# A change to a kernel

A Trainium2 kernel in raw Bass. Each change is traced through the code before it is run; then its result is given, and at the end why.

## The inputs

The reference program's inputs, by name, type and shape:

~~~text
x: float32 [2, 2048, 512]
ctx_1024: float32 [2, 154, 512]
mask_Bx1xSxS2_ff0: float32 [2, 1, 2048, 154]
L0_xattn_wq: float32 [512, 16, 32]
L0_xattn_wk: float32 [512, 16, 32]
L0_xattn_wv: float32 [512, 16, 32]
L0_xattn_wo: float32 [16, 32, 512]
L0_ffn_weight: float32 [512, 512]
L0_ffn_bias: float32 [512]
L0_ffn_so_conv_w: float32 [128, 4]
L0_ffn_so_conv_b: float32 [128]
L0_ffn_so_gamma: float32 [128]
L0_ffn_so_beta: float32 [128]
L0_ffn_so_lin_w: float32 [512, 128]
L0_ffn_so_lin_b: float32 [512]
L0_ffn_si_conv_w: float32 [128, 4]
L0_ffn_si_conv_b: float32 [128]
L0_ffn_si_gamma: float32 [128]
L0_ffn_si_beta: float32 [128]
L0_ffn_si_lin_w: float32 [512, 128]
L0_ffn_si_lin_b: float32 [512]
L1_xattn_W_Q: float32 [512, 512]
L1_xattn_b_Q: float32 [512]
L1_xattn_W_K: float32 [512, 512]
L1_xattn_b_K: float32 [512]
L1_xattn_W_V: float32 [512, 512]
L1_xattn_b_V: float32 [512]
L1_xattn_W_O: float32 [512, 512]
L1_xattn_b_O: float32 [512]
L1_ffn_gate_w: float32 [8, 512]
L1_ffn_w_gate: float32 [8, 256, 512]
L1_ffn_w_up: float32 [8, 256, 512]
L1_ffn_w_down: float32 [8, 512, 256]
~~~

## The kernel

This version passes the check below. Parts that the changes do not touch are left out, as marked.

~~~python
from contextlib import ExitStack
import concourse.bass as bass
from concourse import mybir
F32 = mybir.dt.float32
F32R = mybir.dt.float32r
I32 = mybir.dt.int32
U32 = mybir.dt.uint32
ACT = mybir.ActivationFunctionType
ALU = mybir.AluOpType
AX = mybir.AxisListType
P = 128
D = 512
C = D // P
B = 2
S = 2048
N = B * S
TILES = N // P
GT = 4
GW = GT * P
GROUPS = TILES // GT
GPB = GROUPS // B
H = 16
DH = D // H
QUADS = H // 4
KEYS = 154
KA = 128
KB = 32
KB0 = KEYS - KB
DUP = KA - KB0
QK = 4 * (KA + KB)
EPS = 1e-5
K_TOP = 32
E = 8
I = 256
SLOT_TILES = TILES + E - 1
GONE = -3.0e38
ATT = dict(a_bn=4, a_mv=4, a_ve=1, a_rs=1, a_xn=4, a_tp=4, a_te=4, a_qh=4, qm_done=24, qm_free=24, a_red=20, a_mx=1,
# ... lines 38 to 44 stand in the diff
            si_cw, si_cb, si_g, si_be, si_lw, si_lb, wq1, bq1, wk1, bk1, wv1, bv1, wo1, bo1, gate_w, w_in, w_down, out):
    xs_dram = nc.dram_tensor("sorted_tokens", (SLOT_TILES * P, D), F32, kind="Internal").ap()
    ys_dram = nc.dram_tensor("sorted_outputs", (SLOT_TILES * P, D), F32, kind="Internal").ap()
    x_tiles = x.rearrange("b (t p) d -> p (b t) d", p=P)
    out_tiles = out.rearrange("b (t p) d -> p (b t) d", p=P)
    top = ExitStack()
    with top:
        sems = {}
        def sem(name):
            if name not in sems:
                sems[name] = top.enter_context(nc.semaphore(name))
            return sems[name]
        def at(table, name, group, k):
            return group * table[name] + k
        def scope():
            stack = ExitStack()
            def sb(name, shape, dt=F32):
                return stack.enter_context(nc.sbuf_tensor(name, shape, dt))
            return stack, sb
        bank = [top.enter_context(nc.psum_tensor(f"bank{i}", [P, D], F32)) for i in range(8)]
        def sb(name, shape, dt=F32):
            return top.enter_context(nc.sbuf_tensor(name, shape, dt))
        xr = sb("x_res", [P, TILES, D])
        ident = sb("ident", [P, P])
        zero = sb("zero", [P, C])
        zero_row = sb("zero_row", [P, D])
        bn = sb("bn", [P, GT, 6])
        mv = sb("mv", [P, GT, 2])
        ve = sb("ve", [P, GT])
        expo = sb("expo", [P, TILES])
        rs = sb("rs", [P, GT])
        bn_o = sb("bn_o", [P, GT, 6])
        mv_o = sb("mv_o", [P, GT, 2])
        mv_all = sb("mv_all", [P, TILES, 2])
        rs_all = sb("rs_all", [P, TILES])
        ve_all = sb("ve_all", [P, TILES])
        eps_c = sb("eps_c", [P, TILES])
        att, sb = scope()
        wq = sb("wq", [P, C, D])
# ... lines 84 to 99 left out
        xn = work.enter_context(nc.sbuf_tensor("xn", [P, GT, D], F32))
        xnT = work.enter_context(nc.sbuf_tensor("xnT", [P, C, GW], F32))
        qh = work.enter_context(nc.sbuf_tensor("qh", [P, C, GW], F32R))
        ql = work.enter_context(nc.sbuf_tensor("ql", [P, C, GW], F32R))
        lent = ExitStack()
        rc = lent.enter_context(nc.sbuf_tensor("rc", [P, GW], F32))
        rch = lent.enter_context(nc.sbuf_tensor("rch", [P, GW], F32R))
        rcl = lent.enter_context(nc.sbuf_tensor("rcl", [P, GW], F32R))
        lent.close()
        pr = work.enter_context(nc.sbuf_tensor("probs", [P, 10, GW], F32))
        attnT = xn
        mtmp = work.enter_context(nc.sbuf_tensor("mtmp", [P, 2, D], F32))
        mk_t = work.enter_context(nc.sbuf_tensor("mk_t", [P, GT, KEYS], F32))
        mk_a = work.enter_context(nc.sbuf_tensor("mk_a", [P, GW], F32))
        mk_b = work.enter_context(nc.sbuf_tensor("mk_b", [P, GW], F32))
        work.close()
        ctx_sb = work.enter_context(nc.sbuf_tensor("ctxT", [P, B, C, KEYS], F32))
        ctx_b = work.enter_context(nc.sbuf_tensor("ctx_b", [P, B, C, P], F32))
        wk = work.enter_context(nc.sbuf_tensor("wk", [P, C, D], F32))
        wv = work.enter_context(nc.sbuf_tensor("wv", [P, C, D], F32))
        bk = work.enter_context(nc.sbuf_tensor("bk", [P, C], F32))
        bks = work.enter_context(nc.sbuf_tensor("bks", [P, C], F32))
        bv = work.enter_context(nc.sbuf_tensor("bv", [P, D], F32))
        kf = work.enter_context(nc.sbuf_tensor("kf", [P, 2, KEYS], F32))
        work.close()
        att.close()
        ffn, sb = scope()
        xc = [sb("xc_so", [P, N]), sb("xc_si", [P, N])]
        gst = sb("gst", [P, 2, GROUPS, 6])
        gmv = sb("gmv", [P, 2, 2])
        gve = sb("gve", [P, 2])
        grs = sb("grs", [P, 2])
        gsc = sb("gsc", [P, 2])
        gbi = sb("gbi", [P, 2])
        gtm = sb("gtm", [P, 2])
        cw = sb("cw", [P, 2, 4])
        cb = sb("cb", [P, 2])
        gam = sb("gam", [P, 2])
        bet = sb("bet", [P, 2])
# ... lines 139 to 149 stand in the diff
        fnm = sb("fnm", [P, 2])
        fsum = sb("fsum", [P, 2])
        frc = sb("frc", [P, 2])
        selv = sb("selv", [P, 2, D])
        fxs = sb("fxs", [P, D])
        fxsT = sb("fxsT", [P, D])
        ftmp = sb("ftmp", [P, 2, D])
        fsm = sb("fsm", [P, 2, D])
        sxT = [fxT, sb("sxT", [P, C, GW])]
        ffn.close()
        moe, sb = scope()
        w_in_sb = sb("w_in", [P, E * C * 2 * I])
        w_dn_sb = sb("w_down", [P, E * 2 * D])
        gw = sb("gate_w", [P, C, E])
        mxn = sb("mxn", [P, GT, D])
        mxT = sb("mxT", [P, GT, D])
        below = sb("below", [P, TILES, E])
        cand = sb("cand", [P, TILES, E])
        cmp = sb("cmp", [P, SLOT_TILES, E - 1])
        tiles_f = sb("tiles_f", [P, E])
        start = sb("start", [P, E + 1])
        lgt = sb("lgt", [P, TILES, E])
        top_v = sb("top_v", [P, TILES])
        selx = sb("selx", [P, TILES])
        iota_e = sb("iota_e", [P, E])
        onehot = sb("onehot", [P, TILES, E])
        tri = sb("tri", [P, P])
        ones = sb("ones", [P, P])
        rank = sb("rank", [P, TILES, E])
        cnt = sb("cnt", [P, 2, TILES, E])
        own = sb("own", [P, TILES, E])
        tot = sb("tot", [P, E])
        toti = sb("toti", [P, E], I32)
        prod = sb("prod", [P, TILES, E])
        posf = sb("posf", [P, TILES])
        posi = sb("posi", [P, TILES], I32)
        slot_i = sb("slot_i", [P, SLOT_TILES])
        slot_e = sb("slot_e", [P, SLOT_TILES])
        slot_ei = sb("slot_ei", [P, SLOT_TILES], I32)
# ... lines 189 to 201 left out
        def pipelined(eng, layer, ahead, body):
            ahead(0, 0)
            with eng.Fori(0, GPB - 1) as i:
                body(i, 0, i + 1, 0)
            body(GPB - 1, 0, GPB, 1)
            with eng.Fori(0, GPB - 1) as i:
# ... lines 208 to 246 left out
        def hold(eng, name, value):
            eng.wait_ge(sem(name), value)
            eng.sem_inc(sem("held"), 1)
        def pool_att(pool, layer):
            def rstd(g, b):
                G = layer * GROUPS + g
                pool.wait_ge(sem("a_mv"), at(ATT, "a_mv", G, GT))
                pool.tensor_tensor(ve[:], mv[:, :, 1], eps_c[:, 0:GT], ALU.add).then_inc(sem("a_ve"), 1)
                pool.wait_ge(sem("a_ve"), at(ATT, "a_ve", G, 1))
                pool.tensor_tensor(rs[:], ve[:], expo[:, 0:GT], ALU.pow).then_inc(sem("a_rs"), 1)
                if layer == 1:
                    hold(pool, "a_xn", at(ATT, "a_xn", G, GT))
                    xg = xr[:, bass.ds(g * GT, GT), :]
                    pool.tensor_tensor(xg, xg, bo[:].unsqueeze(1).broadcast_to([P, GT, D]), ALU.add)\
                        .then_inc(sem("a_xb"), 1)
            def body(g, b, n, bn_):
                if n is not None:
# ... lines 264 to 267 left out
        def leave(eng, phase, last, value):
            eng.wait_ge(sem(last), value)
# ... lines 270 to 295 left out
        def act_kv(act, layer):
            scale = float(DH) ** -0.5
            if layer == 1:
                act.wait_ge(sem("bias_in"), 64)
                act.activation(bks[:], bk[:], ACT.Copy, scale=scale).then_inc(sem("bks"), 1)
                act.wait_ge(sem("bks"), 1)
            act.wait_ge(sem("zeroed"), layer * 7 + 7)
            for u in range(B * QUADS):
                bias = bks[:, u % QUADS:u % QUADS + 1] if layer == 1 else 0.0
# ... lines 305 to 307 left out
                act.activation(kf[:, u % 2, :], bank[u % 2][:, 0:KEYS], ACT.Identity, scale=scale, bias=bias)\
                    .then_inc(sem("kT_free"), 1)
                act.wait_ge(sem("kT_free"), U + 3)
                for rows, part, cols in diagonal(u):
                    hi = act.activation(kh[rows, u // QUADS, u % QUADS, cols], kf[rows, u % 2, part], ACT.Copy)
                hi.then_inc(sem("k_hi"), 1)
            act.sem_inc(sem("kv_over"), 1)
        def dve_kv(dve, layer):
# ... lines 316 to 326 left out
            for u in range(B * QUADS):
                U = layer * B * QUADS + u
                dve.wait_ge(sem("k_hi"), U + 1)
                for rows, part, cols in diagonal(u):
                    lo = dve.tensor_tensor(kl[rows, u // QUADS, u % QUADS, cols], kf[rows, u % 2, part],
                                           kh[rows, u // QUADS, u % QUADS, cols], ALU.subtract)
                lo.then_inc(sem("k_split"), 1)
            for b in range(B):
# ... lines 335 to 337 left out
                else:
                    dve.tensor_tensor(va[:, b, :], bank[4][:], bv[:], ALU.add).then_inc(sem("v_free"), 1)
                dve.wait_ge(sem("v_done"), layer * 4 + 2 * b + 2)
                for j in range(4):
                    rows = slice(KB * j, KB * j + KB)
                    dst = vb[rows, b, :, KB * j:KB * j + KB]
                    src = bank[5][rows, :].rearrange("p (q n) -> p q n", q=QUADS)[:, :, KB * j:KB * j + KB]
                    if layer == 0:
                        cp = dve.tensor_copy(dst, src)
                    else:
                        cp = dve.tensor_tensor(dst, src, bv[rows, :].rearrange("p (q n) -> p q n", q=QUADS)
                                               [:, :, KB * j:KB * j + KB], ALU.add)
# ... lines 350 to 367 left out
        def pe_att(pe, layer):
# ... lines 369 to 457 left out
            def project(g, n):
                G = layer * GROUPS + g
                for t in range(GT):
                    if t == 1 and n is not None:
# ... lines 462 to 475 left out
            def body(g, b, n, bn_):
# ... lines 477 to 479 left out
                if n is not None:
                    turn(n)
                for q in range(2):
                    if n is not None:
                        queries(n, q)
                    scores(g, b, q + 2)
                    if n is not None:
                        shifts(n, bn_, q)
                    values(g, b, q + 1)
                if n is not None:
                    queries(n, 2)
                values(g, b, 3)
                if n is not None:
# ... lines 493 to 498 left out
        def act_att(act, layer):
            def feature_major(g):
                G = layer * GROUPS + g
                for t in range(GT):
                    act.wait_ge(sem("a_tp"), at(ATT, "a_tp", G, t + 1))
                    act.activation(xnT[:, :, P * t:P * t + P], bank[t % 2][:].rearrange("p (c n) -> p c n", c=C),
                                   ACT.Copy).then_inc(sem("a_te"), 1)
            def high_queries(g, q):
                G = layer * GROUPS + g
                act.wait_ge(sem("qm_done"), at(ATT, "qm_done", G, 6 * q + 1))
                bias = bq[:, q:q + 1] if layer == 1 else zero[:, q:q + 1]
                act.activation(qh[:, q, :], qm(6 * q)[:], ACT.Identity, bias=bias).then_inc(sem("a_qh"), 1)
            def high_shift(g):
                G = layer * GROUPS + g
                act.wait_ge(sem("a_mt"), at(ATT, "a_mt", G, 1))
                act.activation(neg_max[0:H, :], bank[7][0:H, :], ACT.Copy, scale=-1.0).then_inc(sem("a_mh"), 1)
            def exps(g, q):
                G = layer * GROUPS + g
                for j in range(5):
                    u = 5 * q + j
                    slot = u % 10
                    if layer == 0:
                        act.wait_ge(sem("a_sm"), at(ATT, "a_sm", G, u + 3))
                        act.activation(pr[:, slot, :], pr[:, slot, :], ACT.Exp).then_inc(sem("p_done"), 1)
                    else:
                        act.wait_ge(sem("sc_done"), at(ATT, "sc_done", G, u + 1))
                        act.wait_ge(sem("pv_done"), at(ATT, "pv_done", G, q + 1))
                        act.activation(pr[:, slot, :], bank[4 + u % 2][:], ACT.Exp).then_inc(sem("p_done"), 1)
            def take_values(g, q):
                G = layer * GROUPS + g
                act.wait_ge(sem("pv_done"), at(ATT, "pv_done", G, q + 3))
                act.activation(attnT[:, q, :], bank[6][:], ACT.Copy).then_inc(sem("a_raw"), 1)
# ... lines 531 to 535 left out
            def body(g, b, n, bn_):
# ... lines 537 to 539 left out
                if n is not None:
                    feature_major(n)
                take_values(g, 0)
                for q in range(2):
                    if n is not None:
# ... lines 545 to 547 left out
                if n is not None:
# ... lines 549 to 551 left out
                act.activation(rch[:], rc[:], ACT.Copy).then_inc(sem("a_rh"), 1)
                if n is not None:
# ... lines 554 to 556 left out
        def dve_att(dve, layer):
            def stats(g):
# ... lines 559 to 563 left out
                for t in range(GT):
                    hold(dve, "a_bn", at(ATT, "a_bn", G, t + 1))
                    dve.bn_aggr(mv[:, t, :], bn[:, t, :]).then_inc(sem("a_mv"), 1)
            def normalise(g):
                G = layer * GROUPS + g
                hold(dve, "a_rs", at(ATT, "a_rs", G, 1))
                for t in range(GT):
                    dve.tensor_scalar(xn[:, t, :], tile_of(xr, g, t), mv[:, t, 0:1], rs[:, t:t + 1],
                                      ALU.subtract, ALU.mult).then_inc(sem("a_xn"), 1)
            def low_queries(g, q):
                G = layer * GROUPS + g
                dve.wait_ge(sem("a_qh"), at(ATT, "a_qh", G, q + 1))
                bias = bq[:, q:q + 1] if layer == 1 else zero[:, q:q + 1]
                dve.scalar_tensor_tensor(ql[:, q, :], qm(6 * q)[:], bias, qh[:, q, :], ALU.add, ALU.subtract)\
                    .then_inc(sem("qm_free"), 1)
            def maxima(g, q):
# ... lines 580 to 582 left out
                for t in range(GT + 1):
                    u = 6 * q + 1 + t
                    dve.wait_ge(sem("qm_done"), at(ATT, "qm_done", G, u + 1))
                    if t < GT:
                        dims, args = "p (h k) -> p h k", dict(h=4)
                        dst = mx[:, t, 4 * q:4 * q + 4]
                        mk = mk_t[:, t, 0:KA].unsqueeze(1).broadcast_to([P, 4, KA])
                    else:
                        dims, args = "p (t h k) -> p t h k", dict(t=GT, h=4)
                        dst = mxb[:, :, 4 * q:4 * q + 4]
                        mk = mk_t[:, :, KB0:KEYS].unsqueeze(2).broadcast_to([P, GT, 4, KB])
                    src = qm(u)[:].rearrange(dims, **args)
                    if layer == 0:
# ... lines 596 to 598 left out
                        dve.tensor_tensor(tmp, src, mk, ALU.add).then_inc(sem("qm_free"), 1)
                        dve.wait_ge(sem("qm_free"), at(ATT, "qm_free", G, u + 5))
                        dve.tensor_reduce(dst, tmp, AX.X, ALU.max).then_inc(sem("a_red"), 1)
                    else:
                        dve.tensor_reduce(dst, src, AX.X, ALU.max).then_inc(sem("qm_free"), 1)
# ... lines 604 to 611 left out
            def low_shift(g):
                G = layer * GROUPS + g
                dve.wait_ge(sem("a_mh"), at(ATT, "a_mh", G, 1))
                dve.scalar_tensor_tensor(neg_max[32:32 + H, :], bank[7][0:H, :], -1.0, neg_max[0:H, :],
                                         ALU.mult, ALU.subtract).then_inc(sem("a_ml"), 1)
            def add_mask(g, q):
# ... lines 618 to 623 left out
                for j in range(5):
                    u = 5 * q + j
                    dve.wait_ge(sem("sc_done"), at(ATT, "sc_done", G, u + 1))
                    dve.tensor_tensor(pr[:, u % 10, :], bank[4 + u % 2][:], (mk_a if j < 4 else mk_b)[:], ALU.add)\
# ... lines 628 to 639 left out
            def body(g, b, n, bn_):
# ... lines 641 to 643 left out
                if n is not None:
                    stats(n)
                    normalise(n)
                for q in range(2):
                    if n is not None:
                        low_queries(n, q)
                    add_mask(g, q + 2)
                    if n is not None:
                        maxima(n, q)
                if n is not None:
# ... lines 654 to 656 left out
                if n is not None:
                    maxima(n, 2)
                dve.wait_ge(sem("a_rh"), at(ATT, "a_rh", G, 1))
                dve.tensor_tensor(rcl[:], rc[:], rch[:], ALU.subtract).then_inc(sem("a_rl"), 1)
                if n is not None:
# ... lines 662 to 670 left out
                for t in range(GT):
                    dve.wait_ge(sem("o_done"), at(ATT, "o_done", G, t + 1))
                    dve.tensor_tensor(tile_of(xr, g, t), bank[t % 2][:], tile_of(xr, g, t), ALU.add)\
                        .then_inc(sem("o_free"), 1)
                    if t == 0 and n is not None:
                        low_shift(n)
                    if t >= 1:
                        hold(dve, "o_free", at(ATT, "o_free", G, t + 6))
                        dve.bn_stats(bn_o[:, t - 1, :], tile_of(xr, g, t - 1)).then_inc(sem("o_bn"), 1)
                hold(dve, "o_free", at(ATT, "o_free", G, GT + 6))
                dve.bn_stats(bn_o[:, GT - 1, :], tile_of(xr, g, GT - 1)).then_inc(sem("o_bn"), 1)
                for t in range(GT):
                    hold(dve, "o_bn", at(ATT, "o_bn", G, t + 1))
                    dve.bn_aggr(mv_o[:, t, :], bn_o[:, t, :]).then_inc(sem("o_mv"), 1)
                hold(dve, "o_mv", at(ATT, "o_mv", G, GT))
                dve.tensor_copy(mv_all[:, bass.ds(g * GT, GT), :], mv_o[:]).then_inc(sem("kept"), 1)
            pipelined(dve, layer, ahead, body)
        def pool_all_rstd(pool, layer):
            pool.wait_ge(sem("kept"), (layer + 1) * GROUPS)
            pool.tensor_tensor(ve_all[:], mv_all[:, :, 1], eps_c[:], ALU.add).then_inc(sem("all_ve"), 1)
            pool.wait_ge(sem("all_ve"), layer + 1)
            pool.tensor_tensor(rs_all[:], ve_all[:], expo[:], ALU.pow).then_inc(sem("all_rs"), 1)
        def doubled(eng, ahead, body):
            ahead(0, 0)
            with eng.Fori(0, GROUPS // 2 - 1) as i:
# ... lines 696 to 702 left out
        def dve_stats(dve):
            def normalise(g, par):
                for t in range(GT):
                    hold(dve, "t_tp", at(STAT, "t_tp", g, t + 1))
                    dve.tensor_scalar(fxn[:, t, :], tile_of(xr, g, t), mv_all[:, bass.ds(g * GT + t, 1), 0],
                                      rs_all[:, bass.ds(g * GT + t, 1)], ALU.subtract, ALU.mult)\
                        .then_inc(sem("t_xn"), 1)
            def convolve(g, par):
                hold(dve, "t_te", at(STAT, "t_te", g, 2 * GT))
                hold(dve, "t_cp", at(STAT, "t_cp", g, 2))
                hold(dve, "t_gs", at(STAT, "t_gs", g, 2))
                for c in range(C):
                    for n in range(2):
                        src = sxT[par][:, c, :]
                        if c == 0:
                            dve.tensor_scalar(ge[:, n, :], src, cw[:, n, c:c + 1], cb[:, n:n + 1], ALU.mult, ALU.add)\
                                .then_inc(sem("t_xc"), 1)
                        else:
                            hold(dve, "t_xc", at(STAT, "t_xc", g, 2 * c + n - 1))
                            dve.scalar_tensor_tensor(ge[:, n, :], src, cw[:, n, c:c + 1], ge[:, n, :], ALU.mult,
                                                     ALU.add).then_inc(sem("t_xc"), 1)
                for n in range(2):
                    hold(dve, "t_xc", at(STAT, "t_xc", g, 7 + n))
                    dve.bn_stats(gst[:, n, bass.ds(g, 1), :].rearrange("p a s -> p (a s)"), ge[:, n, :])\
# ... lines 727 to 729 left out
        def pe_stats_group(pe, g):
            for t in range(GT):
                pe.wait_ge(sem("t_xn"), at(STAT, "t_xn", g, t + 1))
                pe.wait_ge(sem("t_te"), at(STAT, "t_te", g, t + 1))
                for c in range(C):
                    mm = pe.transpose(bank[t][:, P * c:P * c + P], fxn[:, t, c::C], ident[:])
                mm.then_inc(sem("t_tp"), 1)
        def act_stats(act):
            def feature_major(g, par):
                for t in range(GT):
                    act.wait_ge(sem("t_tp"), at(STAT, "t_tp", g, t + 5))
                    act.activation(sxT[par][:, :, P * t:P * t + P], bank[t][:].rearrange("p (c n) -> p c n", c=C),
                                   ACT.Copy).then_inc(sem("t_te"), 1)
            def keep(g, par):
                for n in range(2):
                    act.wait_ge(sem("t_xc"), at(STAT, "t_xc", g, 7 + n))
                    act.activation(xc[n][:, bass.ds(g * GW, GW)], ge[:, n, :], ACT.Copy).then_inc(sem("t_cp"), 1)
            doubled(act, feature_major, keep)
        def dve_batch_norm(dve):
            dve.wait_ge(sem("t_gs"), 2 + 2 * GROUPS)
            for n in range(2):
                dve.bn_aggr(gmv[:, n, :], gst[:, n, :, :].rearrange("p g s -> p (g s)")).then_inc(sem("b_mv"), 1)
            dve.wait_ge(sem("b_rs"), 1)
            dve.tensor_tensor(gsc[:], grs[:], gam[:], ALU.mult).then_inc(sem("b_sc"), 1)
            dve.wait_ge(sem("b_sc"), 1)
            dve.tensor_tensor(gtm[:], gmv[:, :, 0], gsc[:], ALU.mult).then_inc(sem("b_sc"), 1)
            dve.wait_ge(sem("b_sc"), 2)
            dve.tensor_tensor(gbi[:], bet[:], gtm[:], ALU.subtract).then_inc(sem("b_sc"), 1)
        def pool_batch_norm(pool):
            pool.wait_ge(sem("b_mv"), 2)
            pool.tensor_tensor(gve[:], gmv[:, :, 1], eps_c[:, 0:2], ALU.add).then_inc(sem("b_ve"), 1)
            pool.wait_ge(sem("b_ve"), 1)
            pool.tensor_tensor(grs[:], gve[:], expo[:, 0:2], ALU.pow).then_inc(sem("b_rs"), 1)
        def pool_ffn_group(pool, g):
            hold(pool, "f_xn", at(FFN, "f_xn", g, GT))
            xg = xr[:, bass.ds(g * GT, GT), :]
            pool.tensor_tensor(xg, xg, bf[:].unsqueeze(1).broadcast_to([P, GT, D]), ALU.add).then_inc(sem("f_xb"), 1)
            pool.wait_ge(sem("f_xb"), at(FFN, "f_xb", g, 1))
            for t in range(GT):
# ... lines 769 to 783 stand in the diff
                    mm = pe.matmul(bank[4 + t % 2][:], fxT[:, c, P * t:P * t + P], wf[:, c, :], start=(c == 0),
                                   stop=(c == C - 1))
                mm.then_inc(sem("full_done"), 1)
            def sparse(t):
                pe.wait_ge(sem("f_xs"), at(FFN, "f_xs", g, t + 1 + GT))
                pe.wait_ge(sem("f_te"), at(FFN, "f_te", g, GT + t + 1))
                for c in range(C):
                    mm = pe.transpose(bank[t % 2][:, P * c:P * c + P], fxs[:, c::C], ident[:])
                mm.then_inc(sem("f_tp"), 1)
                pe.wait_ge(sem("f_te"), at(FFN, "f_te", g, GT + t + 3))
                pe.wait_ge(sem("f_sum"), at(FFN, "f_sum", g, t + 1))
                for c in range(C):
# ... lines 796 to 802 stand in the diff
                for c in range(C):
                    mm = pe.transpose(bank[t % 2][:, P * c:P * c + P], fxn[:, t, c::C], ident[:])
                mm.then_inc(sem("f_tp"), 1)
            pe.wait_ge(sem("f_te"), at(FFN, "f_te", g, GT + 2))
# ... lines 807 to 818 stand in the diff
                    .then_inc(sem("f_te"), 1)
            for t in range(GT):
# ... lines 821 to 830 stand in the diff
                    hold(dve, "f_xs", at(FFN, "f_xs", g, t + 1))
                    dve.tensor_scalar(fxn[:, t, :], tile_of(xr, g, t), mv_all[:, bass.ds(g * GT + t, 1), 0],
                                      rs_all[:, bass.ds(g * GT + t, 1)], ALU.subtract, ALU.mult)\
                        .then_inc(sem("f_xn"), 1)
            def combine(g, t):
                dve.wait_ge(sem("full_free"), at(FFN, "full_free", g, t + 3))
                dve.wait_ge(sem("in_done"), at(FFN, "in_done", g, t + 1))
                dve.wait_ge(sem("f_x"), at(FFN, "f_x", g, t + 1))
                dve.tensor_tensor(fsm[:, t % 2, :], bank[6 + t % 2][:], ftmp[:, t % 2, :], ALU.add)\
                    .then_inc(sem("f_sum"), 1)
            def top(g, t, earlier):
                last = [0, 0]
                def then(n, ins):
# ... lines 844 to 875 stand in the diff
                dve.wait_ge(sem("f_sel"), at(FFN, "f_sel", g, 2 * t + 1))
                dve.wait_ge(sem("f_tp"), at(FFN, "f_tp", g, GT + t))
                dve.scalar_tensor_tensor(fxs[:], selv[:, 1, :], frc[:, 1:2], fxn[:, t, :], ALU.mult, ALU.mult)\
                    .then_inc(sem("f_xs"), 1)
                dve.wait_ge(sem("f_rc"), at(FFN, "f_rc", g, 2 * t + 2))
                dve.wait_ge(sem("f_sel"), at(FFN, "f_sel", g, 2 * t + 2))
                dve.wait_ge(sem("full_done"), at(FFN, "full_done", g, t + 1))
                dve.scalar_tensor_tensor(ftmp[:, t % 2, :], bank[4 + t % 2][:], frc[:, 0:1], selv[:, 0, :],
                                         ALU.mult, ALU.mult).then_inc(sem("full_free"), 1)
            def group(g, before):
                steps[0] = 0
                normalise(g)
                top(g, 0, before)
                for t in range(1, GT):
                    top(g, t, (g, t - 1))
            steps = [0]
            group(0, None)
            with dve.Fori(1, GROUPS) as g:
                group(g, (g - 1, GT - 1))
            combine(GROUPS - 1, GT - 1)
        def sp_experts(sp):
            sp.wait_ge(sem("att1_over"), 5)
            sp.dma_start(gw[:], gate_w.rearrange("(p c) e -> p c e", c=C)).then_inc(sem("gate_in"), 16)
            for e in range(E):
                sp.dma_start(w_in_sb[:, e * C * D:(e + 1) * C * D],
                             w_in[e].rearrange("(p c) n -> p (c n)", c=C)).then_inc(sem("w_in"), 16)
                sp.dma_start(w_dn_sb[:, e * 2 * D:(e + 1) * 2 * D].rearrange("p (i n) -> p i n", i=2),
                             w_down[e].rearrange("(i p) n -> p i n", p=P)).then_inc(sem("w_in"), 16)
            for r in range(4):
                sp.wait_ge(sem(f"scattered{r}"), 16 * TILES // 4)
            def load(k, j):
                sp.dma_start(tx[:, j, :], xs_dram[bass.ds(k * P, P), :]).then_inc(sem(f"tx_in{j}"), 16)
            def store(k, j):
                sp.wait_ge(sem("e_yo"), k + 3)
                sp.dma_start(ys_dram[bass.ds(k * P, P), :], yo[:, j, :]).then_inc(sem(f"ys_out{j}"), 16)
            for k in range(4):
                if k >= 2:
                    sp.wait_ge(sem("tx_used"), k - 1)
                load(k, k % 2)
            store(0, 0)
            with sp.Fori(2, SLOT_TILES // 2) as i:
# ... lines 917 to 928 left out
        def dve_gate_apply(dve, g):
            for t in range(GT):
                hold(dve, "g_tp", at(GATE, "g_tp", g, t + 1))
                dve.tensor_scalar(mxn[:, t, :], tile_of(xr, g, t), mv_all[:, bass.ds(g * GT + t, 1), 0],
                                  rs_all[:, bass.ds(g * GT + t, 1)], ALU.subtract, ALU.mult).then_inc(sem("g_xn"), 1)
        def dve_gate_keep(dve, g):
            hold(dve, "g_lg", at(GATE, "g_lg", g, 2))
            dve.tensor_copy(lgt[:, bass.ds(g * GT, GT), :], bank[4][:, 0:GT * E].rearrange("p (t e) -> p t e", e=E))\
                .then_inc(sem("g_cp"), 1)
        def dve_gate(dve):
            dve.wait_ge(sem("all_rs"), 2)
            dve_gate_apply(dve, 0)
            with dve.Fori(1, GROUPS) as g:
# ... lines 942 to 962 left out
        def act_gate_group(act, g):
            for t in range(GT):
# ... lines 965 to 967 left out
                act.activation(mxT[:, t, :], bank[t][:], ACT.Copy).then_inc(sem("g_te"), 1)
# ... lines 969 to 981 left out
        def dve_sort(dve):
# ... lines 983 to 992 left out
            then(dve.scalar_tensor_tensor(cand[:], below[:], float(E), over(iota_e[:], TILES), ALU.mult, ALU.add))
# ... lines 994 to 999 left out
            src = 0
            shift = 1
            while shift < TILES:
                then(dve.tensor_copy(cnt[:, 1 - src, 0:shift, :], cnt[:, src, 0:shift, :]))
                then(dve.tensor_tensor(cnt[:, 1 - src, shift:, :], cnt[:, src, shift:, :],
                                       cnt[:, src, 0:TILES - shift, :], ALU.add))
                src = 1 - src
                shift *= 2
            then(dve.tensor_scalar(tot[:], cnt[:, src, TILES - 1, :], float(P - 1), None, ALU.add))
# ... lines 1009 to 1012 left out
            for e in range(E):
                then(dve.tensor_tensor(start[:, e + 1:e + 2], start[:, e:e + 1], tiles_f[:, e:e + 1], ALU.add))
            then(dve.tensor_tensor(cmp[:], bc(slot_i[:], E - 1), over(start[:, 1:E], SLOT_TILES), ALU.is_ge))
            then(dve.tensor_reduce(slot_e[:], cmp[:], AX.X, ALU.add))
            dve.tensor_copy(slot_ei[:], slot_e[:]).then_inc(sem("slot_expert"), 1)
            then(dve.tensor_tensor(prod[:], cnt[:, src, :, :], own[:], ALU.subtract))
            then(dve.tensor_tensor(rank[:], bank[0][:, 0:TILES * E].rearrange("p (t e) -> p t e", e=E), prod[:],
                                   ALU.add))
            then(dve.scalar_tensor_tensor(prod[:], over(start[:, 0:E], TILES), float(P), rank[:], ALU.mult, ALU.add))
            then(dve.tensor_tensor(rank[:], prod[:], onehot[:], ALU.mult))
            then(dve.tensor_reduce(posf[:], rank[:], AX.X, ALU.add))
            dve.tensor_copy(posi[:], posf[:]).then_inc(sem("places"), 1)
            dve.wait_ge(sem("s_exp"), 1)
            then(dve.tensor_scalar(rwe[:], rwe[:], 1.0, None, ALU.add))
            then(dve.reciprocal(rw[:], rwe[:]))
            then(dve.tensor_tensor(srs[:], rs_all[:], rw[:], ALU.mult))
            for t in range(TILES):
                if t >= 4:
                    dve.wait_ge(sem(f"scattered{t % 4}"), 16 * (t // 4))
                dve.tensor_scalar(xs[:, t % 4, :], xr[:, t, :], mv_all[:, t, 0:1], srs[:, t:t + 1], ALU.subtract,
# ... lines 1033 to 1045 left out
        def pe_experts(pe):
# ... lines 1047 to 1079 left out
            with pe.Fori(0, (SLOT_TILES - 3) // 2) as i:
# ... lines 1081 to 1088 left out
            last = SLOT_TILES - 1
            into(last - 1, 1)
            turn_h(last - 2, 0)
            turn(last, 0, last // 2)
            down(last - 2, 0)
            into(last, 0)
            turn_h(last - 1, 1)
            down(last - 1, 1)
            turn_h(last, 0)
            down(last, 0)
        def act_experts(act):
# ... lines 1100 to 1102 left out
            with act.Fori(0, SLOT_TILES // 2) as i:
# ... lines 1104 to 1106 left out
        def dve_experts(dve):
# ... lines 1108 to 1128 left out
            with dve.Fori(0, (SLOT_TILES - 3) // 2) as i:
                step(2 * i, 0)
                step(2 * i + 1, 1)
            last = SLOT_TILES - 1
            step(last - 2, 0)
            product_turned(last - 1, 1)
            product(last, 0)
            outputs(last - 1, 1)
            product_turned(last, 0)
            outputs(last, 0)
# ... lines 1139 to 1149 left out
        def dve_final(dve):
            for t in range(TILES):
                dve.wait_ge(sem(f"gathered{t % 3}"), 16 * (t // 3 + 1))
                dve.tensor_tensor(xr[:, t, :], xr[:, t, :], yg[:, t % 3, :], ALU.add).then_inc(sem("final"), 1)
        @block.sync
        def _(sp):
# ... lines 1156 to 1195 left out
            with sp.Fori(1, GPB) as i:
                load_x(i + 1)
                load_masks(0, i)
            with sp.Fori(0, GPB - 1) as i:
# ... lines 1200 to 1204 left out
            for n, (a, b_, g_, be_, l_, lb_) in enumerate([(so_cw, so_cb, so_g, so_be, so_lw, so_lb),
# ... lines 1206 to 1208 left out
                sp.dma_start(gam[:, n:n + 1], g_.rearrange("(p a) -> p a", a=1)).then_inc(sem("ffn_in"), 16)
                sp.dma_start(bet[:, n:n + 1], be_.rearrange("(p a) -> p a", a=1)).then_inc(sem("ffn_in"), 16)
                sp.dma_start(lw[:, n, :], l_).then_inc(sem("ffn_in"), 16)
                sp.dma_start(lb[:, n, :], lb_.partition_broadcast(P)).then_inc(sem("ffn_in"), 16)
            sp.dma_start(wf[:], w_ffn.rearrange("(p c) n -> p c n", c=C)).then_inc(sem("ffn_in"), 16)
            sp.dma_start(bf[:], b_ffn.partition_broadcast(P)).then_inc(sem("ffn_in"), 16)
            sp.sem_inc(sem("ffn_over"), 1)
            load_weights(1)
            sp.sem_inc(sem("att1_over"), 1)
            sp_experts(sp)
        @block.gpsimd
        def _(pool):
            pool_constants(pool)
            pool_att_setup(pool, 0)
            enter_groups(pool, 0)
            pool_att(pool, 0)
            leave(pool, "att0_over", "a_rs", 8)
            pool_all_rstd(pool, 0)
            pool_batch_norm(pool)
            with pool.Fori(0, GROUPS) as g:
                pool_ffn_group(pool, g)
            leave(pool, "ffn_over", "f_x", 2 + 8 * 4)
            pool_att_setup(pool, 1)
            enter_groups(pool, 1)
            pool_att(pool, 1)
            leave(pool, "att1_over", "a_xb", 8)
            pool_all_rstd(pool, 1)
            pool.wait_ge(sem("att1_over"), 5)
            pool_sort(pool)
            pool_scatter(pool)
            pool_gather(pool)
        @block.tensor
        def _(pe):
            pe_kv(pe, 0)
            pe_att_start(pe, 0)
            pe_att(pe, 0)
            leave(pe, "att0_over", "o_done", GROUPS * GT)
            pe.sem_inc(sem("t_tp"), 4)
            pe.wait_ge(sem("att0_over"), 5)
# ... lines 1248 to 1255 stand in the diff
            pe_att_start(pe, 1)
            pe_att(pe, 1)
            leave(pe, "att1_over", "o_done", 2 * GROUPS * GT)
            pe.wait_ge(sem("att1_over"), 5)
            pe.sem_inc(sem("g_tp"), 4)
            pe.sem_inc(sem("g_lg"), 1)
            pe.wait_ge(sem("gate_in"), 16)
            with pe.Fori(0, GROUPS) as g:
                pe_gate_group(pe, g)
            pe_sort(pe)
            pe_experts(pe)
        @block.scalar
        def _(act):
            act.sem_inc(sem("kT_free"), 2)
            act.sem_inc(sem("a_te"), 2)
            act_kv(act, 0)
            enter_groups(act, 0)
            act_att(act, 0)
            leave(act, "att0_over", "a_rh", GROUPS)
            act.sem_inc(sem("t_te"), 4)
            act.sem_inc(sem("t_cp"), 2)
# ... lines 1277 to 1287 stand in the diff
            enter_groups(act, 1)
            act_att(act, 1)
            leave(act, "att1_over", "a_rh", 2 * GROUPS)
            act.sem_inc(sem("g_te"), 4)
            act.wait_ge(sem("att1_over"), 5)
            with act.Fori(0, GROUPS) as g:
                act_gate_group(act, g)
            act.wait_ge(sem("s_top"), 1)
            act.activation(rwe[:], top_v[:], ACT.Exp, scale=-1.0).then_inc(sem("s_exp"), 1)
            act_experts(act)
        @block.vector
        def _(dve):
            dve.sem_inc(sem("k_split"), 2)
            dve.sem_inc(sem("v_free"), 2)
            dve.sem_inc(sem("qm_free"), 4)
            dve.sem_inc(sem("o_free"), 6)
            dve.sem_inc(sem("a_raw"), 1)
            dve.sem_inc(sem("mask_t_free"), 1)
            dve.sem_inc(sem("a_sm"), 2)
            dve.sem_inc(sem("a_red"), 2)
            dve.sem_inc(sem("a_at"), 1)
            dve.sem_inc(sem("mask_free"), 1)
            dve_kv(dve, 0)
            enter_groups(dve, 0)
# ... lines 1312 to 1324 stand in the diff
            leave(dve, "ffn_over", "f_sum", 2 + 8 * 4)
            dve.wait_ge(sem("ffn_over"), 5)
            dve_kv(dve, 1)
            enter_groups(dve, 1)
            dve_att(dve, 1)
            leave(dve, "att1_over", "kept", 2 * GROUPS)
            dve.sem_inc(sem("ys_out0"), 16)
            dve.sem_inc(sem("ys_out1"), 16)
            dve.sem_inc(sem("g_cp"), 1)
            dve.sem_inc(sem("e_te"), 2)
            dve.sem_inc(sem("e_hh"), 2)
            dve.sem_inc(sem("e_hT"), 2)
            dve.sem_inc(sem("e_yo"), 2)
            dve.wait_ge(sem("att1_over"), 5)
            dve_gate(dve)
            dve_sort(dve)
            dve_experts(dve)
            dve_final(dve)
_INS = ["x", "ctxT", "mask", "maskT", "wq0", "wk0", "wv0", "wo0", "w_ffn", "b_ffn", "so_cw", "so_cb", "so_g", "so_be",
        "so_lw", "so_lb", "si_cw", "si_cb", "si_g", "si_be", "si_lw", "si_lb", "wq1", "bq1", "wk1", "bk1", "wv1", "bv1",
        "wo1", "bo1", "gate_w", "w_in", "w_down"]
def kernel(**inputs):
    import numpy as _np
    import concourse.bacc as _bacc
    from concourse import mybir as _mybir
    from concourse.bass_utils import run_bass_kernel_spmd as _run
    a = {k: _np.asarray(v) for k, v in inputs.items()}
    f, t = "L0_ffn_", "L1_xattn_"
    given = dict(
        x=a["x"], ctxT=a["ctx_1024"].transpose(0, 2, 1), mask=a["mask_Bx1xSxS2_ff0"],
        maskT=a["mask_Bx1xSxS2_ff0"][:, 0].transpose(0, 2, 1),
        wq0=a["L0_xattn_wq"].reshape(D, D), wk0=a["L0_xattn_wk"].reshape(D, D), wv0=a["L0_xattn_wv"].reshape(D, D),
        wo0=a["L0_xattn_wo"].reshape(D, D), w_ffn=a[f + "weight"], b_ffn=a[f + "bias"],
        so_cw=a[f + "so_conv_w"], so_cb=a[f + "so_conv_b"], so_g=a[f + "so_gamma"], so_be=a[f + "so_beta"],
        so_lw=a[f + "so_lin_w"].T, so_lb=a[f + "so_lin_b"], si_cw=a[f + "si_conv_w"], si_cb=a[f + "si_conv_b"],
        si_g=a[f + "si_gamma"], si_be=a[f + "si_beta"], si_lw=a[f + "si_lin_w"].T, si_lb=a[f + "si_lin_b"],
        wq1=a[t + "W_Q"].T, bq1=a[t + "b_Q"].reshape(C, P).T, wk1=a[t + "W_K"].T, bk1=a[t + "b_K"].reshape(C, P).T, wv1=a[t + "W_V"].T,
        bv1=a[t + "b_V"], wo1=a[t + "W_O"].T, bo1=a[t + "b_O"], gate_w=a["L1_ffn_gate_w"].T,
        w_in=_np.concatenate([a["L1_ffn_w_gate"], a["L1_ffn_w_up"]], axis=1).transpose(0, 2, 1),
# ... lines 1364 to 1366 left out
    for name in _INS:
        v = _np.ascontiguousarray(given[name])
        arrays[f"in_{name}"] = v
        args.append(nc.dram_tensor(f"in_{name}", v.shape, _mybir.dt.from_np(v.dtype), kind="ExternalInput").ap())
    args.append(nc.dram_tensor("out_x", (B, S, D), F32, kind="ExternalOutput").ap())
# ... lines 1372 to 1374 left out
~~~

## The check

Each version is built for the chip and then run in the instruction-level simulator with its race detector on. The run must end, and the outputs must be finite and agree with the reference within bounds. A version can fail by a data race, a semaphore race, a deadlock, NaN or inf, wrong values, a read of memory that it has not written, or a refusal by the build. The simulator fills memory that was never written with NaN and refuses most reads of bytes that still belong to an earlier tile. The race detector takes semaphore waits and drains, with what follows from them, as order. Queue order serves between TensorE's matmuls and transposes, except in the row-tile case below; on another engine it does not order a compute instruction's write after an earlier compute instruction's read, whatever the distance. It also counts as data races, when nothing orders them, two engines on one PSUM bank and 32-partition quadrant, reads included; two matmuls from different row tiles of one tiling mode into one bank and quadrant; and two Pool instructions in which different Q7 cores both read or both write the same 16 partitions, the cores being counted from each operand's start partition. A wait on an engine's compute instruction covers its earlier compute instructions. Most reads of SBUF or PSUM bytes last written under another tensor's name are refused, padding included.

## Change 1, to the kernel above

~~~diff
--- before.py
+++ after.py
@@ -38,7 +38,7 @@
            a_mt=1, a_mh=1, a_ml=1, sc_done=20, a_sm=20, p_done=20, pv_done=4, a_raw=4, a_rc=1, a_rh=1, a_rl=1,
            spread=4, a_at=4, o_done=4, o_free=4, o_bn=4, o_mv=4)
 STAT = dict(t_xn=4, t_tp=4, t_te=4, t_xc=8, t_cp=2, t_gs=2)
-FFN = dict(f_xn=4, f_xb=1, f_tp=8, f_te=8, f_ge=2, lg_done=8, lg_free=8, f_top=64, f_nm=8, f_ex=8, f_rc=8, f_sel=8,
+FFN = dict(f_xn=4, f_xb=1, f_tp=8, f_te=8, f_ge=2, lg_done=8, f_top=64, f_nm=8, f_ex=8, f_rc=8, f_sel=8,
            f_xs=4, full_done=4, full_free=4, in_done=4, f_sum=4, f_x=4)
 GATE = dict(g_xn=4, g_tp=4, g_te=4, g_lg=1, g_cp=1)
 def program(nc, x, ctxT, mask, maskT, wq0, wk0, wv0, wo0, w_ffn, b_ffn, so_cw, so_cb, so_g, so_be, so_lw, so_lb,
@@ -139,11 +139,12 @@
         wf = sb("wf", [P, C, D])
         lw = sb("lw", [P, 2, D])
         lb = sb("lb", [P, 2, D])
+        lbr = sb("lbr", [P, 2, D], F32R)
+        one_r = sb("one_r", [P, P], F32R)
         bf = sb("bf", [P, D])
         fxn = sb("fxn", [P, GT, D])
         fxT = sb("fxT", [P, C, GW])
         ge = sb("ge", [P, 2, GW])
-        Lg = sb("Lg", [P, 2, D])
         Wk = sb("Wk", [P, 2, 2, D])
         ex = sb("ex", [P, 2, D])
         m8 = sb("m8", [P, 2, 8])
@@ -769,15 +770,16 @@
                 hold(pool, "f_sum", at(FFN, "f_sum", g, t + 3))
                 pool.tensor_tensor(tile_of(xr, g, t), tile_of(xr, g, t), fsm[:, t % 2, :], ALU.add)\
                     .then_inc(sem("f_x"), 1)
-        def pe_ffn_group(pe, g):
-            def logits(t):
-                for n in (1, 0):
-                    u = 2 * t + 1 - n
-                    pe.wait_ge(sem("lg_free"), at(FFN, "lg_free", g, u + 1))
-                    if t == 0:
-                        pe.wait_ge(sem("f_ge"), at(FFN, "f_ge", g, 2 - n))
-                    pe.matmul(bank[2 + u % 2][:], ge[:, n, P * t:P * t + P], lw[:, n, :], start=True, stop=True)\
-                        .then_inc(sem("lg_done"), 1)
+        def pe_logits(pe, g, t):
+            for n in (1, 0):
+                pe.wait_ge(sem("f_top"), at(FFN, "f_top", g, 16 * t + 4 - n))
+                pe.wait_ge(sem("f_ex"), at(FFN, "f_ex", g, 2 * t + 2 - n))
+                if t == 0:
+                    pe.wait_ge(sem("f_ge"), at(FFN, "f_ge", g, 2 - n))
+                pe.matmul(bank[3 - n][:], ge[:, n, P * t:P * t + P], lw[:, n, :], start=True, stop=False)
+                pe.matmul(bank[3 - n][:], one_r[0:64, :], lbr[0:64, n, :], start=False, stop=True)\
+                    .then_inc(sem("lg_done"), 1)
+        def pe_ffn_group(pe, g, following):
             def full(t):
                 pe.wait_ge(sem("full_free"), at(FFN, "full_free", g, t + 1))
                 for c in range(C):
@@ -796,7 +798,6 @@
                     mm = pe.matmul(bank[6 + t % 2][:], fxsT[:, P * c:P * c + P], wf[:, c, :], start=(c == 0),
                                    stop=(c == C - 1))
                 mm.then_inc(sem("in_done"), 1)
-            logits(0)
             for t in range(GT):
                 pe.wait_ge(sem("f_xn"), at(FFN, "f_xn", g, t + 1))
                 pe.wait_ge(sem("f_te"), at(FFN, "f_te", g, t + 1))
@@ -807,12 +808,15 @@
             for t in range(GT):
                 full(t)
                 if t + 1 < GT:
-                    logits(t + 1)
+                    pe_logits(pe, g, t + 1)
+                elif following is not None:
+                    pe_logits(pe, following, 0)
                 sparse(t)
-        def act_ffn_group(act, g):
+        def act_gelu(act, g):
             for n in (1, 0):
                 act.activation(ge[:, n, :], xc[n][:, bass.ds(g * GW, GW)], ACT.Gelu, bias=gbi[:, n:n + 1],
                                scale=gsc[:, n:n + 1]).then_inc(sem("f_ge"), 1)
+        def act_ffn_group(act, g, following):
             for t in range(GT):
                 act.wait_ge(sem("f_tp"), at(FFN, "f_tp", g, t + 1))
                 act.activation(fxT[:, :, P * t:P * t + P], bank[t % 2][:].rearrange("p (c n) -> p c n", c=C), ACT.Copy)\
@@ -821,10 +825,22 @@
                 for n in (1, 0):
                     u = 2 * t + 1 - n
                     act.wait_ge(sem("f_nm"), at(FFN, "f_nm", g, u + 1))
-                    act.activation(ex[:, n, :], Lg[:, n, :], ACT.Exp, bias=fnm[:, n:n + 1],
+                    act.wait_ge(sem("f_top"), at(FFN, "f_top", g, 16 * t + 20 - n))
+                    act.activation(ex[:, n, :], bank[3 - n][:], ACT.Exp, bias=fnm[:, n:n + 1],
                                    accum_out=fsum[:, n:n + 1]).then_inc(sem("f_ex"), 1)
+                if t == GT - 1 and following is not None:
+                    act_gelu(act, following)
                 act.wait_ge(sem("f_tp"), at(FFN, "f_tp", g, GT + t + 1))
                 act.activation(fxsT[:], bank[t % 2][:], ACT.Copy).then_inc(sem("f_te"), 1)
+        def act_bias_rows(act):
+            act.wait_ge(sem("bias_zero"), 2)
+            act.activation(lbr[0:1, :, :], lb[0:1, :, :], ACT.Copy).then_inc(sem("bias_hi"), 1)
+        def dve_bias_rows(dve):
+            dve.memset(lbr[:].bitcast(F32), 0.0).then_inc(sem("bias_zero"), 1)
+            dve.memset(one_r[:].bitcast(F32), 1.0).then_inc(sem("bias_zero"), 1)
+            dve.wait_ge(sem("bias_hi"), 1)
+            dve.tensor_tensor(lbr[32:33, :, :], lb[0:1, :, :], lbr[0:1, :, :], ALU.subtract)\
+                .then_inc(sem("bias_lo"), 1)
         def dve_ffn(dve):
             def normalise(g):
                 for t in range(GT):
@@ -844,32 +860,28 @@
                     steps[0] += 1
                     last[n] = steps[0]
                     ins.then_inc(sem("f_top"), 1)
-                for n in (1, 0):
-                    u = 2 * t + 1 - n
-                    dve.wait_ge(sem("lg_done"), at(FFN, "lg_done", g, u + 1))
-                    dve.tensor_tensor(Lg[:, n, :], bank[2 + u % 2][:], lb[:, n, :], ALU.add).then_inc(sem("lg_free"), 1)
                 for k in range(K_TOP // 8):
                     for n in (1, 0):
                         if k == 0:
-                            hold(dve, "lg_free", at(FFN, "lg_free", g, 2 * t + 4 - n))
+                            hold(dve, "lg_done", at(FFN, "lg_done", g, 2 * t + 2 - n))
                         else:
-                            hold(dve, "f_top", at(FFN, "f_top", g, last[n]))
-                        src = Lg[:, n, :] if k == 0 else Wk[:, n, 1 - k % 2, :]
+                            hold(dve, "f_top", at(FFN, "f_top", g, 16 + last[n]))
+                        src = bank[3 - n][:] if k == 0 else Wk[:, n, 1 - k % 2, :]
                         then(n, dve.max(m8[:, n, :], src))
                     for n in (1, 0):
-                        hold(dve, "f_top", at(FFN, "f_top", g, last[n]))
+                        hold(dve, "f_top", at(FFN, "f_top", g, 16 + last[n]))
                         if k == 0:
                             dve.tensor_scalar(fnm[:, n:n + 1], m8[:, n, 0:1], -1.0, None, ALU.mult)\
                                 .then_inc(sem("f_nm"), 1)
-                        src = Lg[:, n, :] if k == 0 else Wk[:, n, 1 - k % 2, :]
+                        src = bank[3 - n][:] if k == 0 else Wk[:, n, 1 - k % 2, :]
                         then(n, dve.match_replace(Wk[:, n, k % 2, :], m8[:, n, :], src, GONE))
                     if k == 2 and earlier:
                         combine(*earlier)
                 for n in (1, 0):
                     u = 2 * t + 1 - n
-                    dve.wait_ge(sem("f_ex"), at(FFN, "f_ex", g, u + 1))
+                    dve.wait_ge(sem("f_ex"), at(FFN, "f_ex", g, u + 3))
                     dve.reciprocal(frc[:, n:n + 1], fsum[:, n:n + 1]).then_inc(sem("f_rc"), 1)
-                    dve.wait_ge(sem("f_top"), at(FFN, "f_top", g, last[n]))
+                    dve.wait_ge(sem("f_top"), at(FFN, "f_top", g, 16 + last[n]))
                     dve.scalar_tensor_tensor(selv[:, n, :], Wk[:, n, 1, :], 0.9 * GONE, ex[:, n, :], ALU.is_le,
                                              ALU.mult).then_inc(sem("f_sel"), 1)
                 dve.wait_ge(sem("f_rc"), at(FFN, "f_rc", g, 2 * t + 1))
@@ -1248,8 +1260,11 @@
             pe.wait_ge(sem("ffn_in"), 14 * 16)
             with pe.Fori(0, GROUPS) as g:
                 pe_stats_group(pe, g)
-            with pe.Fori(0, GROUPS) as g:
-                pe_ffn_group(pe, g)
+            pe.wait_ge(sem("bias_lo"), 1)
+            pe_logits(pe, 0, 0)
+            with pe.Fori(0, GROUPS - 1) as g:
+                pe_ffn_group(pe, g, g + 1)
+            pe_ffn_group(pe, GROUPS - 1, None)
             leave(pe, "ffn_over", "in_done", 8 * 4)
             pe.wait_ge(sem("ffn_over"), 5)
             pe_kv(pe, 1)
@@ -1277,11 +1292,14 @@
             act.sem_inc(sem("f_te"), 2)
             act.wait_ge(sem("att0_over"), 5)
             act.wait_ge(sem("ffn_in"), 14 * 16)
+            act_bias_rows(act)
             act_stats(act)
             act.wait_ge(sem("b_sc"), 3)
             act.wait_ge(sem("t_cp"), 2 + 2 * GROUPS)
-            with act.Fori(0, GROUPS) as g:
-                act_ffn_group(act, g)
+            act_gelu(act, 0)
+            with act.Fori(0, GROUPS - 1) as g:
+                act_ffn_group(act, g, g + 1)
+            act_ffn_group(act, GROUPS - 1, None)
             leave(act, "ffn_over", "f_te", 2 + 8 * 8)
             act.wait_ge(sem("ffn_over"), 5)
             act_kv(act, 1)
@@ -1312,13 +1330,15 @@
             dve_att(dve, 0)
             leave(dve, "att0_over", "kept", GROUPS)
             dve.sem_inc(sem("t_gs"), 2)
-            dve.sem_inc(sem("lg_free"), 2)
+            dve.sem_inc(sem("f_top"), 16)
+            dve.sem_inc(sem("f_ex"), 2)
             dve.sem_inc(sem("full_free"), 2)
             dve.sem_inc(sem("f_x"), 2)
             dve.sem_inc(sem("f_xs"), 4)
             dve.sem_inc(sem("f_sum"), 2)
             dve.wait_ge(sem("att0_over"), 5)
             dve.wait_ge(sem("ffn_in"), 14 * 16)
+            dve_bias_rows(dve)
             dve_stats(dve)
             dve_batch_norm(dve)
             dve_ffn(dve)
~~~

### Trace

1. Hunks in order.
   - `FFN`: drops `lg_free`.
   - Buffers: adds `lbr` [P,2,512] F32R and `one_r` [P,128] F32R, drops `Lg`.
   - `pe_logits`: now a function of (g, t). It waits on `f_top`, `f_ex` and `f_ge`, then issues two matmuls into `bank[3 - n]` and increments `lg_done`.
   - `pe_ffn_group`: `logits(0)` goes; the next group's tile 0 is issued before `sparse(3)`.
   - ACT: `act_gelu` is split out and runs for the next group after the last exps. Exp reads PSUM and has a new `f_top` wait.
   - New `act_bias_rows` and `dve_bias_rows`, with `bias_zero`, `bias_hi`, `bias_lo`.
   - `top`: the bias add is removed, max and match_replace read the bank, and `f_top`/`f_ex` waits shift by 16 and 2.
   - Drivers: peeled loops, and initial increments `f_top` 16 and `f_ex` 2.

2. Space. Growth is 4096 + 512 − 4096 = 512 bytes per partition. The visible FFN tensors come to about 111 KiB, beside `xr` at 64 KiB and a few KiB of small tensors. That is well below 208 KiB.

3. Bias rows: who writes the bytes first? DVE memsets all of `lbr` and `one_r`, `bias_zero` = 2. ACT waits 2 and writes `lbr[0:1]`, `bias_hi` = 1. DVE waits for that and writes `lbr[32:33]` from `lb[0:1]` and `lbr[0:1]`. PE waits `bias_lo` 1, which also covers both memsets. The matmul reads rows 0 to 63, all written under these names. `lb` is loaded: six DMAs for each n plus `wf` and `bf` make 14, and both engines wait `14 * 16`. ACT waits on DVE and DVE on ACT in sequence, so there is no cycle.

4. Are these operands legal? The subtract has both SBUF inputs at partition 0, so one quadrant, and output at 32, like `low_shift`, which writes `neg_max[32:32 + H, :]` from partition 0. The bias matmul has K=64, M=128, N=512, both sides F32R, output one bank. Row 0 holds the rounded bias, row 32 the remainder, the others zero, and the stationary is ones, so every output partition gets hi + lo, which is the bias. It has `start=False` after a `start=True` fp32 matmul over the same whole bank, so the bits are set and it accumulates. The Trainium skill does not say that an fp32 and an fp32r matmul may share a group, nor forbid it; a builder refusal remains a small unknown.

5. Could the two matmuls count as different row tiles? One has K=128, the other K=64, both at row 0. The rule concerns different row tiles of one tiling mode. Only row position 0 is ever used in the 64-row mode here, and the full-array matmul is another mode. The skill has MATMULs complete in program order, so the sum is ordered.

6. `f_top` counts. Each k gives max n=1, max n=0, replace n=1, replace n=0: 4 increments, 16 a tile, 64 a group, matching the table. Tile t's k=0 replace of n is step 16t+4−n, so the semaphore value is 16+64g+16t+4−n. ACT waits `16 * t + 20 - n`: the same number. Hence exp reads the bank only after DVE's last read of it. While ACT reads bank 2, DVE may read bank 3, a different bank.

7. PE reuse of the bank at tile t+1 waits 64g+16(t+1)+4−n, the same replace step. `f_ex` starts at 2; exp (t,n) brings it to 8g+2t+4−n. PE waits 2(t+1)+2−n = 2t+4−n. Sample g=3, t=2, n=0: `f_ex` 24+6=30, produced by exp of tile 1: 24+2+4=30. For the next group, 64(g+1)+4−n equals 16+64g+48+4−n, and 8(g+1)+2−n equals 8g+6+4−n. First trip: waits of 3 and 4 on `f_top`, 1 and 2 on `f_ex`, all met by the initial increments.

8. First use of banks 2 and 3 after statistics: does ACT still read them? PE waits `f_ge`, whose Gelu follows the statistics evacuations on ACT, and a wait covers earlier instructions. That orders the write.

9. Is the initial `f_ex` increment racing with ACT's? The first exp needs `f_nm`, which comes from DVE after its `sem_inc`. The order is fixed, so no wait can be met by another increment first.

10. Removed `lg_free` hold: it waited on a DVE instruction and so covered earlier DVE work; the new hold is on `lg_done`. What does max of tile t now overwrite? `m8[:, n]`, last read by the previous tile's k=3 replace. Before each selv the code waits `16 + last[n]`, that replace, for both n. The k=0 replace writes `Wk[:, n, 0]`, last read by the same instruction. `Wk[:, n, 1]` was read by selv; the `f_sel` waits at 2t+1 and 2t+2 cover both. `fnm` rewriting follows the `f_ex` wait. `frc` and `selv` are rewritten after `f_top` waits on instructions of the current tile, which cover the old readers.

11. DVE's `f_ex` wait is now u+3 = 2t+4−n, the exact exp. `ex` and `fsum` are overwritten by exp only after `f_nm` of the new tile, later on DVE than the old selv and reciprocal.

12. Early Gelu of the next group overwrites `ge`. Have all logits matmuls read it? Both exps of tile 3 waited on `f_top` steps that needed `lg_done` of tile 3 for n=1 and n=0, and PE's earlier matmuls are covered. The first `act_gelu(0)` has the `b_sc` and `t_cp` waits before it. `f_ge` for group g ends at 2g+1 and 2g+2, as waited.

13. Deadlock. PE order near the end is full(2), logits(3), sparse(2), full(3), logits(next,0), sparse(3). Logits(next,0) needs replace k=0 and exp of tile 3 and the next Gelu. DVE reaches that replace after finishing top(2), which needs `full_done` 3 and `f_tp` from sparse(1), both earlier. ACT reaches exp(3) after sparse(2)'s transposes, and Gelu stands before its `f_tp` wait for sparse(3). combine(2) in top(3) waits sparse(2), earlier too. Then sparse(3) needs `f_xs` from top(3), whose waits are satisfied. The last group passes `None`, leaving no surplus logits or Gelu.

14. PSUM as a source of max and match_replace: VectorE reads PSUM in any dtype, with one PSUM tensor input each; `m8` is in SBUF. Exp from PSUM is ordinary for ScalarE.

15. Values. The logits carry the bias to about hi+lo accuracy, and fnm, exp and selection all read the same bank, so they are consistent.

16. Weighing: no fault follows from the printed lines. The riskiest new access is ACT's exp on a bank DVE also reads; `at(FFN, "f_top", g, 16 * t + 20 - n)` closes it. Remaining doubt is the mixed fp32/fp32r group and F32R bitcast memset at build. The forecast is a pass.

Verdict before the run: it passes the check (chance of passing: 83 in 100).

### Result

The version passed the check.

## Why change 1 passed

A near version failed with a data race:

~~~text
PsumBankConflict: PSUM bank conflict (core 0): Activation READ(bank2) and the earlier DVE READ(bank2) both use PSUM bank 2, partitions 0-31, and nothing orders them: the earlier instruction is DVE instruction #994 and engine Activation is only synchronized with DVE instructions through #993.
Prior Instruction I-8356 : DVE MatchReplace out=[dt.float32@Wk_set+1024:[[2048, 128], [1, 512]]] in=[dt.float32@m8_set+8:[[16, 128], [1, 8]], dt.float32@bank2_set:[[512, 128], [1, 512]]] imm_value=-3e+38  update:S[f_top]++1
[cut]
~~~

From that version to this one:

~~~diff
--- before.py
+++ after.py
@@ -826,4 +826,5 @@
                     u = 2 * t + 1 - n
                     act.wait_ge(sem("f_nm"), at(FFN, "f_nm", g, u + 1))
+                    act.wait_ge(sem("f_top"), at(FFN, "f_top", g, 16 * t + 20 - n))
                     act.activation(ex[:, n, :], bank[3 - n][:], ACT.Exp, bias=fnm[:, n:n + 1],
                                    accum_out=fsum[:, n:n + 1]).then_inc(sem("f_ex"), 1)
~~~

Before this change DVE copied the logits out with `dve.tensor_tensor(Lg[:, n, :], bank[2 + u % 2][:], ...)`, and `Exp`, `max` and `match_replace` all read `Lg` in SBUF. Now ACT and DVE both read `bank[3 - n]`.

The deciding rule is that two engines may not use one PSUM bank and 32-partition quadrant unordered, reads included. The check states it, the message applies it, and the Trainium skill's PSUM page reports that such read pairs collide on silicon.

`f_nm` alone is too early. DVE increments it on the `fnm` `tensor_scalar`, and the k=0 `match_replace`, which reads the bank again, follows. The near version lacked only `act.wait_ge(sem("f_top"), at(FFN, "f_top", g, 16 * t + 20 - n))`. Its message shows an ACT read of bank 2 against DVE #994, a `MatchReplace` writing `Wk_set+1024` and reading `m8_set+8`, so n=1, k=0. ACT was synchronized only through #993, likely that `tensor_scalar`.

With the line, ACT waits for 64g + 16t + 20 − n. DVE starts `f_top` at 16, and that replace is step 16t + 4 − n of the group, so the value is reached exactly when DVE's last read of the bank completes. PE's rewrite of the bank then waits on the same replace and on `f_ex` from the exp.

On a chip. No chip run of this version is shown, and a pass in the simulator leaves that open.

The trace in hindsight. The forecast was right. Step 6 decided it: it recounted the `f_top` value and matched it to the added ACT wait, and step 16 named that access as the riskiest, which is where the near version failed. The pass settles the doubt in steps 4 and 16: the build accepts an fp32 and an fp32r matmul in one accumulation group, and the memsets through `bitcast(F32)`. Step 3's six DMAs per n rest partly on left-out lines.

To carry over. When a change lets two engines read a PSUM bank directly instead of an SBUF copy, check that the second reader waits on the first engine's last read of that bank, not on an earlier result derived from it.
